# A change to a kernel

A Trainium2 kernel in raw Bass. Each change is traced through the code before it is run; then its result is given, and at the end why.

## The inputs

The reference program's inputs, by name, type and shape:

~~~text
x: float32 [64, 64, 1024]
cond_128: float32 [64, 128]
fside_S_0: float32 [64]
L0_cond_weight: float32 [64, 16, 9]
L0_cond_c_weight: float32 [64, 128]
L0_ffn_gate_w: float32 [1025, 3]
L0_ffn_gate_b: float32 [3]
L0_ffn_w1: float32 [3, 1024, 1024]
L0_ffn_b1: float32 [3, 1024]
L0_ffn_w2: float32 [3, 1024, 1024]
L0_ffn_b2: float32 [3, 1024]
~~~

## The kernel

This version passes the check below. Parts that the changes do not touch are left out, as marked.

~~~python
import concourse.bass as bass
from concourse import mybir
from contextlib import ExitStack
B, C, L = 64, 64, 1024
E, D = 3, 1024
CG, K = 16, 9
NC = 128
P = 128
J = L // 2
TAPS2 = 5
VIS = int(C * 0.3)
SLOTS, FEW = 6, 4
SIXES, FOURS = 20, 3
GROUPS = SIXES + FOURS
NSLOT = SIXES * SLOTS + FOURS * FEW
EARLY = 24
CUTS = (FOURS + 1) ** 2
MOST = -(-B // SLOTS)
ROWS = B + SLOTS
KC = D // P
TT = SLOTS * C // P
N = SLOTS * C
UNITS = 16
RING = 4
XR = 4
def past(n, k):
    return not isinstance(n, int) or n >= k
def size(g):
    return FEW if isinstance(g, int) and g >= SIXES else SLOTS
def slots_before(g):
    return SIXES * SLOTS + (g - SIXES) * FEW if isinstance(g, int) and g >= SIXES else g * SLOTS
def tiles_before(g):
    return (SIXES * SLOTS + (g - SIXES) * FEW) // 2 if isinstance(g, int) and g >= SIXES else g * TT
def fits():
    cuts = [(i, j, FOURS - i - j) for i in range(FOURS + 1) for j in range(FOURS + 1 - i)]
    large = lambda n, f: max(0, -(-(n - FEW * f) // SLOTS))
    return all(any(large(a - SLOTS, cut[0]) + large(b, cut[1]) + large(2 * B - a - b, cut[2]) <= SIXES - 1 for cut in cuts)
               for a in range(-(-2 * EARLY // E), B + 1) for b in range(B - a, B + 1))
assert fits()
def build(nc, x, cond, bias, conv_w, ctx_w, gate_w, gate_b, w1, b1, w2, b2, out):
    f32, f32r, i32 = mybir.dt.float32, mybir.dt.float32r, mybir.dt.int32
    ALU, ACT, AX = mybir.AluOpType, mybir.ActivationFunctionType, mybir.AxisListType
    ds = bass.ds
    ctx, conv_mem = ExitStack(), ExitStack()
    def sb(name, shape, dt=f32, mem=None):
        return (mem or ctx).enter_context(nc.sbuf_tensor(name, shape, dt))
    def sem(name):
        return ctx.enter_context(nc.semaphore(name))
    with ctx:
        h_park = nc.dram_tensor("h_park", (ROWS, P, KC * C), f32, kind="Internal").ap()
        bank = [ctx.enter_context(nc.psum_tensor(f"bank{i}", [P, 512], f32)) for i in range(8)]
        ident = sb("ident", [P, P])
        w_raw = sb("w_raw", [P, RING, 1024])
        w_hi = sb("w_hi", [P, RING, 1024], f32r)
        w_lo = sb("w_lo", [P, RING, 1024], f32r)
        h_raw = sb("h_raw", [P, SLOTS, KC * C])
        h_hi = sb("h_hi", [P, SLOTS, KC * C], f32r)
        h_lo = sb("h_lo", [P, SLOTS, KC * C], f32r)
        traits = sb("traits", [P, E, 4 + 3 * KC])
        b2_all = sb("b2_all", [P, E, D])
        stat = sb("stat", [P, B, 4])
        fold = sb("fold", [P, C])
        before = sb("before", [B, B])
# ... lines 64 to 71 left out
        coefs = sb("coefs", [P, NSLOT // 2])
# ... lines 73 to 76 left out
        route = sb("route", [P, 3120])
# ... lines 78 to 80 left out
        coef_now = sb("coef_now", [P, TT])
        def cb(name, shape, dt=f32):
            return sb(name, shape, dt, conv_mem)
# ... lines 84 to 112 left out
        act_hi = sb("act_hi", [P, KC, N], f32r)
        act_lo = sb("act_lo", [P, KC, N], f32r)
        acc = sb("acc", [P, TT, D])
        s_c, s_cw, s_bias, s_wn, s_gate = sem("s_c"), sem("s_cw"), sem("s_bias"), sem("s_wn"), sem("s_gate")
        s_b1, s_b2, s_gl = sem("s_b1"), sem("s_b2"), sem("s_gl")
        of_group_done, ident_done, consts, zeros_done = sem("of_group_done"), sem("ident_done"), sem("consts"), sem("zeros_done")
        pad_zero, pool_step, spare_rows = sem("pad_zero"), sem("pool_step"), sem("spare_rows")
        blocks_done, blocks_tr, small_tr, small_done, ctx_mm, shift_done, gate_done = (
            sem("blocks_done"), sem("blocks_tr"), sem("small_tr"), sem("small_done"), sem("ctx_mm"), sem("shift_done"), sem("gate_done"))
        dve_step, b1_tr = sem("dve_step"), sem("b1_tr")
        x_in = [sem(f"x_in{i}") for i in range(XR)]
        x_copied = sem("x_copied")
        x_hi_done, x_lo_done, conv_mm, shift_ready = sem("x_hi_done"), sem("x_lo_done"), sem("conv_mm"), sem("shift_ready")
        conv_done, abs_done, logit_done, stat_saved = sem("conv_done"), sem("abs_done"), sem("logit_done"), sem("stat_saved")
        tr_mm, ht_done = sem("tr_mm"), sem("ht_done")
        h_out = [sem(f"h_out{i}") for i in range(2)]
        fold_mm, exp_in, exp_done, pick_in, pick_mm, row_in, row_mm, hot_in, hot_mm, routed, early_routed = (
            sem("fold_mm"), sem("exp_in"), sem("exp_done"), sem("pick_in"), sem("pick_mm"), sem("row_in"), sem("row_mm"), sem("hot_in"), sem("hot_mm"), sem("routed"), sem("early_routed"))
        w_in = [sem(f"w_in{i}") for i in range(RING)]
        h_in = [sem(f"h_in{i}") for i in range(SLOTS)]
        w_hi_done, w_lo_done, unit_mm = sem("w_hi_done"), sem("w_lo_done"), sem("unit_mm")
        h_hi_done, h_lo_done = sem("h_hi_done"), sem("h_lo_done")
        two_done, funcs_done, act_done, act_hi_done, act_lo_done = sem("two_done"), sem("funcs_done"), sem("act_done"), sem("act_hi_done"), sem("act_lo_done")
        traits_now, coef_ready = sem("traits_now"), sem("coef_ready")
        mixed = sem("mixed")
        acc_in, acc_b2, acc_done, acc_out = sem("acc_in"), sem("acc_b2"), sem("acc_done"), sem("acc_out")
        block = ctx.enter_context(nc.Block())
        HOT, ROW, SEL, REST = 1296, 2060, 860, 872
        L1_BANK = 2 * TT
        H_STEPS = {9: (0, 2), 10: (2, 4), 11: (4, 6)}
        H_STEPS_0 = {13: (0, 2), 14: (2, 4), 15: (4, 6)}
        H_EARLY = {B - 3: (0,), B - 2: (1, 2), B - 1: (3, 4, 5)}
        EARLY_AT = EARLY // 4 + 1
        @block.sync
        def _(sp):
            sp.dma_start(w_nat[0:C], conv_w).then_inc(s_wn, 16)
            def conv_step(n, it, j):
                if j is not None:
                    if past(n, XR):
                        sp.wait_ge(x_lo_done, n - XR + 1)
                    sp.dma_start(x_raw[0:C, j, :], x[ds(n, 1)].rearrange("b c l -> (b c) l")).then_inc(x_in[j], 16)
                    sp.dma_start(x_raw[C:P, j, 0:L - 1], x[ds(n, 1), :, 1:L].rearrange("b c l -> (b c) l")).then_inc(x_in[j], 16)
                    if j == XR - 1:
                        sp.dma_start(out[ds(n - j, XR)].rearrange("b c l -> (b c) l"),
                                     x[ds(n - j, XR)].rearrange("b c l -> (b c) l")).then_inc(x_copied, 16)
                if past(n, 4):
                    par = (n if j is None else j) % 2
                    sp.wait_ge(ht_done, n - 3)
                    sp.dma_start(h_park[ds(n - 4, 1)].rearrange("b p n -> (b p) n"), ht[:, par, :]).then_inc(h_out[par], 16)
            conv_step(0, 0, 0)
            conv_step(1, 0, 1)
            for q in range(2):
                sp.dma_start(bias_col[q * C:(q + 1) * C, :], bias.rearrange("(n a) -> n a", a=1)).then_inc(s_bias, 16)
            gate_flat = gate_w.rearrange("(a n) e -> a (n e)", a=1)
            for q in range(2):
                sp.dma_start(gate_row[q * C:(q + 1) * C, 0:E * (D - 1)],
                             gate_flat[:, E * q:E * (q + D - 1)].to_broadcast([C, E * (D - 1)])).then_inc(s_gate, 16)
            conv_step(2, 0, 2)
            conv_step(3, 0, 3)
            sp.dma_start(b1_nat[:, :], b1.rearrange("e (m f) -> (e m) f", f=P)).then_inc(s_b1, 16)
            sp.dma_start(gate_last[:, :], gate_w[D:D + 1, :].to_broadcast([B, E])).then_inc(s_gl, 16)
            sp.dma_start(gate_bias[:, :], gate_b.rearrange("(a e) -> a e", a=1).to_broadcast([B, E])).then_inc(s_gl, 16)
            with sp.Fori(1, B // XR) as it:
                for j in range(XR):
                    conv_step(it * XR + j, it, j)
            def row(g, s):
                return sp.value_load(table[0:1, ds(slots_before(g) + s, 1)], min_val=0, max_val=ROWS - 1)
            def load_h(g):
                for s in range(size(g)):
                    sp.dma_start(h_raw[:, s, :], h_park[ds(row(g, s), 1)].rearrange("b p n -> (b p) n")).then_inc(h_in[s], 16)
            def load_w(e, u):
                if u < 8:
                    src = w1[ds(e, 1), :, u * P:(u + 1) * P].rearrange("e (p k) f -> (e p) k f", k=KC)
                    dst = w_raw[:, u % RING, :].rearrange("p (k f) -> p k f", k=KC)
                else:
                    k, half = (u - 8) % 4, (u - 8) // 4
                    src = w2[ds(e, 1), 2 * k * P:(2 * k + 2) * P, half * 512:(half + 1) * 512].rearrange("e (t p) d -> (e p) t d", p=P)
                    dst = w_raw[:, u % RING, :].rearrange("p (t d) -> p t d", t=2)
                sp.dma_start(dst, src).then_inc(w_in[u % RING], 16)
            sp.wait_ge(early_routed, 2)
            for par in range(2):
                sp.wait_ge(h_out[par], 16 * (EARLY // 2))
            e = sp.value_load(table[0:1, NSLOT:NSLOT + 1], min_val=0, max_val=E - 1)
            load_h(0)
            for u in range(RING):
                load_w(e, u)
                conv_step(B + u, None, None)
            def load_acc(g):
                for s in range(size(g)):
                    sp.dma_start(acc[C * (s % 2):C * (s % 2) + C, s // 2, :],
                                 out[ds(row(g, s), 1)].rearrange("b c l -> (b c) l")).then_inc(acc_in, 16)
            def store_acc(g, cols=slice(0, D)):
                for s in range(size(g)):
                    sp.dma_start(out[ds(row(g, s), 1), :, cols].rearrange("b c l -> (b c) l"),
                                 acc[C * (s % 2):C * (s % 2) + C, s // 2, cols]).then_inc(acc_out, 16)
            def group(g, first=False, last=False):
                e = sp.value_load(table[0:1, ds(g + NSLOT, 1)], min_val=0, max_val=E - 1)
                for u in range(UNITS):
                    unit = g * UNITS + u
                    if past(g, 1) or u >= RING:
                        sp.wait_ge(w_lo_done, unit - RING + 1)
                    if not (first and u < RING):
                        load_w(e, u)
                    if first and u == RING:
                        for i in range(E):
                            sp.dma_start(b2_all[:, i, :], b2[i:i + 1, :].to_broadcast([P, D])).then_inc(s_b2, 16)
                    if first and u == 6:
                        sp.wait_ge(zeros_done, 1)
                        for i in range(SLOTS):
                            sp.dma_start(h_park[B + i], zeros[:, 0:KC * C]).then_inc(spare_rows, 16)
                    if first and u == 8:
                        for i in range(SLOTS * C // P):
                            sp.dma_start(out[B + 2 * i:B + 2 * i + 2].rearrange("b c l -> (b c) l"), zeros[:, :]).then_inc(spare_rows, 16)
                    if u == (12 if first else 6) and not last:
                        if first:
                            sp.wait_ge(h_out[0], 16 * (B // 2))
                            sp.wait_ge(h_out[1], 16 * (B // 2))
                            sp.wait_ge(spare_rows, 16 * (SLOTS * C // P + SLOTS))
                            sp.wait_ge(routed, 2)
                        sp.wait_ge(h_lo_done, slots_before(g + 1))
                        load_h(g + 1)
                    if u == 9 and past(g, 1):
                        sp.wait_ge(acc_done, 2 * tiles_before(g))
                        store_acc(g - 1)
                    if u == 11:
                        if first:
                            sp.wait_ge(x_copied, 16 * (B // XR))
                        if past(g, 1):
                            sp.wait_ge(acc_out, slots_before(g) * 16)
                        load_acc(g)
            group(0, first=True)
# ... lines 244 to 247 left out
            for half in range(2):
                sp.wait_ge(acc_done, 2 * tiles_before(GROUPS) - (1 - half) * FEW // 2)
                store_acc(GROUPS - 1, slice(half * 512, (half + 1) * 512))
            sp.wait_ge(acc_out, (NSLOT + FEW) * 16)
        @block.gpsimd
        def _(pool):
            step = [0]
            def link(ins):
                step[0] += 1
                ins.then_inc(pool_step, 1)
                pool.wait_ge(pool_step, step[0])
            def select(t, fill, base, mult, pattern, cmp=ALU.not_equal):
                link(pool.affine_select(out=t, in_=t, compare_op=cmp, fill=fill, base=base, pattern=pattern, channel_multiplier=mult))
            link(pool.memset(of_group[:, :], 1.0))
# ... lines 262 to 271 left out
            pool.memset(zeros[:, :], 0.0).then_inc(zeros_done, 1)
            def conv_step(n, j):
                if j is not None:
                    if past(n, 2):
                        pool.wait_ge(conv_done, n - 1)
                    pool.tensor_copy(shift_now[:, j % 2:j % 2 + 1], shift[:, ds(n, 1)]).then_inc(shift_ready, 1)
                if past(n, 1):
                    par = ((j or 0) + 1) % 2
                    pool.wait_ge(abs_done, n)
                    pool.wait_ge(logit_done, n)
                    pool.tensor_copy(stat[:, ds(n - 1, 1), :].rearrange("p b k -> p (b k)"), stat_now[:, par, :]).then_inc(stat_saved, 1)
            pool.wait_ge(shift_done, 1)
            for j in range(4):
# ... lines 285 to 304 left out
            link(pool.affine_select(out=rank[:, :].rearrange("p (i j) -> p i j", j=FOURS + 1), in_=rank[:, :].rearrange("p (i j) -> p i j", j=FOURS + 1),
                                    compare_op=ALU.is_ge, fill=0.0, base=FOURS, pattern=two, channel_multiplier=0))
            pool.iota(steps[:, :], [[SLOTS, MOST]], base=0, channel_multiplier=0, **kw).then_inc(consts, 1)
            with pool.Fori(1, B // 4) as it:
                for j in range(4):
                    conv_step(it * 4 + j, j)
            conv_step(B, None)
            def group(g, first=False):
                e = pool.value_load(table[0:1, ds(g + NSLOT, 1)], min_val=0, max_val=E - 1)
                if past(g, 1):
                    pool.wait_ge(funcs_done, g * KC)
                    pool.wait_ge(act_done, g * KC)
                pool.tensor_copy(now[:, :], traits[:, ds(e, 1), :].rearrange("p e k -> p (e k)")).then_inc(traits_now, 1)
                if first:
                    pool.wait_ge(routed, 3)
                if past(g, 1):
                    pool.wait_ge(acc_done, 2 * tiles_before(g))
                pool.tensor_copy(coef_now[:, 0:size(g) // 2], coefs[:, ds(tiles_before(g), size(g) // 2)]).then_inc(coef_ready, 1)
            pool.wait_ge(early_routed, 2)
            group(0, first=True)
            with pool.Fori(1, SIXES) as g:
                group(g)
            for g in range(SIXES, GROUPS):
                group(g)
        @block.scalar
        def _(act):
            act.dma_start(w_nat[C:P], conv_w).then_inc(s_wn, 16)
            act.dma_start(c_nat[:, :], cond).then_inc(s_c, 16)
            for q in range(2):
                act.dma_start(cw_nat[q * C:(q + 1) * C, :], ctx_w).then_inc(s_cw, 16)
            def split_x(n, it, j):
                act.wait_ge(x_in[j], it * 32 + 32)
                if past(n, 2):
                    act.wait_ge(conv_mm, n - 1)
                act.activation(x_hi[:, j % 2, 2:2 + J], x_raw[:, j, 0:L:2], ACT.Copy).then_inc(x_hi_done, 1)
            def conv_step(n, it, j):
                par = (j + 1) % 2
                if past(n, 1):
                    act.wait_ge(conv_mm, n)
                    act.wait_ge(shift_ready, n)
                    if past(n, 3):
                        act.wait_ge(tr_mm, n - 2)
                        act.wait_ge(logit_done, n - 2)
                    act.activation(conv[:, par, :].rearrange("m (k p) -> m k p", k=4), bank[par][:, :].rearrange("m (p k) -> m k p", k=4),
                                   ACT.Identity, bias=shift_now[:, par:par + 1]).then_inc(conv_done, 1)
                if not (isinstance(n, int) and n + 1 >= B):
                    split_x(n + 1, it + (j + 1) // XR, (j + 1) % XR)
                if past(n, 1):
                    act.wait_ge(conv_done, n)
                    if past(n, 3):
                        act.wait_ge(stat_saved, n - 2)
                    act.activation(junk_a[:, par, :], conv[:, par, :], ACT.Abs, accum_out=stat_now[:, par, 3:4]).then_inc(abs_done, 1)
# ... lines 357 to 369 left out
            def split_h(g, s):
                act.wait_ge(h_in[s], g * 16 + 16)
                act.activation(h_hi[:, s, :], h_raw[:, s, :], ACT.Copy).then_inc(h_hi_done, 1)
            def split_w(unit, it4, r):
                act.wait_ge(w_in[r], it4 * 16 + 16)
                if past(unit, RING):
                    act.wait_ge(unit_mm, unit - RING + 1)
                act.activation(w_hi[:, r, :], w_raw[:, r, :], ACT.Copy).then_inc(w_hi_done, 1)
            for n in range(B - XR, B + 1):
                conv_step(n, n // XR, n % XR)
# ... lines 380 to 386 left out
            def group(g, first=False, last=False):
                for u in range(UNITS):
                    m = u - 1
                    if 0 <= m < KC:
                        if m == 0:
                            act.wait_ge(traits_now, g + 1)
                        act.wait_ge(unit_mm, g * UNITS + u)
                        if past(g, 1) or m >= 2:
                            act.wait_ge(act_done, g * KC + m - 1)
                        n, par = size(g) * C, m % 2
                        ps = bank[L1_BANK + par][:, 0:n]
                        act.activation(zz[:, par, 0:n], ps, ACT.Identity, scale=now[:, 2:3], bias=now[:, 4 + KC + m:5 + KC + m])
                        act.activation(th[:, par, 0:n], ps, ACT.Tanh, scale=now[:, 3:4], bias=now[:, 4 + 2 * KC + m:5 + 2 * KC + m]).then_inc(two_done, 1)
                        act.activation(ge[:, par, 0:n], ps, ACT.Gelu, bias=now[:, 4 + m:5 + m]).then_inc(funcs_done, 1)
                    if not (last and u + 3 >= UNITS):
                        split_w(g * UNITS + u + 3, g * 4 + (u + 3) // 4, (u + 3) % 4)
                    if 0 <= m < KC:
                        act.wait_ge(act_done, g * KC + m + 1)
                        act.activation(act_hi[:, m, 0:n], act_f[:, par, 0:n], ACT.Copy).then_inc(act_hi_done, 1)
                    if not last:
                        for s in range(*(H_STEPS_0 if first else H_STEPS).get(u, (0, 0))):
                            if s == 0:
                                act.wait_ge(unit_mm, g * UNITS + KC)
                            if s < size(g + 1):
                                split_h(g + 1, s)
                    if first and u == 7:
                        act.wait_ge(exp_in, 1)
                        act.activation(route[0:B, 192:384], route[0:B, 0:192], ACT.Exp).then_inc(exp_done, 1)
            group(0, first=True)
            with act.Fori(1, SIXES - 1) as g:
                group(g)
            for g in range(SIXES - 1, GROUPS):
                group(g, last=g == GROUPS - 1)
        @block.vector
        def _(dve):
            step = [0]
            def link(ins):
                step[0] += 1
                ins.then_inc(dve_step, 1)
                dve.wait_ge(dve_step, step[0])
            dve.memset(w_blocks[0:C, K:K + 1, :], 0.0)
            dve.memset(w_blocks[C:P, 0:1, :], 0.0)
# ... lines 429 to 443 left out
            def split_x(n, j):
                dve.wait_ge(x_hi_done, n + 1)
                dve.tensor_tensor(x_lo[:, j % 2, 2:2 + J], x_raw[:, j, 0:L:2], x_hi[:, j % 2, 2:2 + J].bitcast(f32),
                                  ALU.subtract).then_inc(x_lo_done, 1)
            def conv_step(n, it, j):
                par = (j + 1) % 2
                if past(n, 2):
                    dve.wait_ge(tr_mm, n - 1)
                    if past(n, 4):
                        dve.wait_ge(h_out[j % 2], it * 32 + (j - 2) // 2 * 16)
                    dve.tensor_copy(ht[:, j % 2, :], bank[2 + j % 2][:, :]).then_inc(ht_done, 1)
                if not (isinstance(n, int) and n + 1 >= B):
                    split_x(n + 1, (j + 1) % XR)
                if past(n, 1) and not (isinstance(n, int) and n > B):
                    dve.wait_ge(conv_done, n)
                    if not past(n, 2):
                        dve.wait_ge(gate_done, 1)
                    if past(n, 3):
                        dve.wait_ge(stat_saved, n - 2)
                    for e in range(E):
                        last = dve.tensor_tensor_reduce(out=junk_l[:, par, e, :], in0=conv[:, par, :], in1=gate[:, e, :], scale=1.0, scalar=0.0,
                                                        op0=ALU.mult, op1=ALU.add, accum_out=stat_now[:, par, e:e + 1])
                    last.then_inc(logit_done, 1)
# ... lines 467 to 471 left out
            dve.wait_ge(s_bias, 32)
            dve.tensor_scalar(shift[:, :], bank[7][:, 0:B], bias_col[:, 0:1], None, ALU.add).then_inc(shift_done, 1)
            r = lambda a, n, rows=B: route[0:rows, a:a + n]
            lge, exe = [r(64 * e, C) for e in range(E)], [r(192 + 64 * e, C) for e in range(E)]
# ... lines 476 to 496 left out
            A = bank[4]
# ... lines 498 to 522 left out
            def early_pairs():
# ... lines 524 to 536 left out
                dve.scalar_tensor_tensor(out=rows[0][b, 0:SLOTS], in0=slot_no[b, 0:SLOTS], scalar=their_slot[b], in1=rel[b, 0:SLOTS],
                                         op0=ALU.is_equal, op1=ALU.mult).then_inc(row_in, 1)
            def early_table():
                link(dve.tensor_scalar(lead, fav[:, 0:1], 0.5, None, ALU.is_lt))
                dve.tensor_tensor(table[0:1, NSLOT:NSLOT + 1], lead[0:1], fav[0:1, 2:3], ALU.add).then_inc(early_routed, 1)
                dve.wait_ge(row_mm, 1)
                dve.tensor_tensor(table[0:1, 0:SLOTS], bank[6][0:1, 0:SLOTS], spare[0:1, 0:SLOTS], ALU.add).then_inc(early_routed, 1)
            def choose_all():
                dve.wait_ge(fold_mm, 2)
                choose(A, B)
                dve.tensor_tensor(rest_sel, sel, early[:, :], ALU.subtract).then_inc(pick_in, 1)
                dve.tensor_scalar(first[:, 0:1], wins[:, 0:1], 0.5, None, ALU.is_lt)
                dve.tensor_scalar(first[:, 1:2], wins[:, 1:2], -0.5, None, ALU.is_lt)
                dve.tensor_scalar(first[:, 2:3], wins[:, 2:3], 1.5, None, ALU.is_gt)
            def plan_groups():
                dve.wait_ge(pick_mm, 2)
                dve.memset(ahead2[:, :, 0:1], 0.0)
# ... lines 554 to 571 left out
                link(last)
                dve.tensor_tensor(table[0:1, NSLOT + 1:NSLOT + GROUPS], ge0[0:1, :], ge1[0:1, :], ALU.add).then_inc(routed, 1)
            def plan_slots():
                place = bank[5][0:B, 8:8 + E]
                dve.tensor_scalar(in_large, own[0:B, 0:E], float(SLOTS), None, ALU.mult)
# ... lines 577 to 585 left out
                for e in range(E):
                    last = dve.scalar_tensor_tensor(out=rows[e], in0=slot_no[:, :], scalar=slot[:, e:e + 1], in1=rel[:, :], op0=ALU.is_equal, op1=ALU.mult)
                last.then_inc(row_in, 1)
                for e in range(E):
                    dve.tensor_scalar(hot[e], slot_no[:, :], slot[:, e:e + 1], None, ALU.is_equal)
            def keep_rows():
                dve.wait_ge(row_mm, 2)
                dve.tensor_tensor(table[0:1, SLOTS:NSLOT], bank[5][0:1, 256 + SLOTS:256 + NSLOT], spare[0:1, SLOTS:NSLOT], ALU.add).then_inc(routed, 1)
            def below_top():
                for e in range(E):
                    last = dve.tensor_scalar(lge[e], A[0:B, 64 * e:64 * e + 64], add[:, e:e + 1], None, ALU.add)
                dve.tensor_tensor(second, sel, first, ALU.subtract)
                link(last)
                link(dve.tensor_tensor(top, lge[0], lge[1], ALU.max))
                link(dve.tensor_tensor(top, top, lge[2], ALU.max))
                for e in range(E):
                    last = dve.tensor_tensor(lge[e], lge[e], top, ALU.subtract)
                last.then_inc(exp_in, 1)
            def weigh():
                dve.wait_ge(exp_done, 1)
                link(dve.tensor_tensor(t0, exe[0], exe[1], ALU.add))
                link(dve.tensor_tensor(t0, t0, exe[2], ALU.add))
                link(dve.reciprocal(t0, t0))
                for e in range(E):
                    last = dve.tensor_tensor(exe[e], exe[e], t0, ALU.mult)
                link(last)
                dve.tensor_tensor(top, exe[0], exe[1], ALU.max)
                link(dve.tensor_tensor(low, exe[0], exe[1], ALU.min))
                dve.tensor_tensor(t1, top, exe[2], ALU.min)
                link(dve.tensor_tensor(v0, top, exe[2], ALU.max))
                link(dve.tensor_tensor(v1, low, t1, ALU.max))
                link(dve.scalar_tensor_tensor(out=rd, in0=v0, scalar=1e-8, in1=v1, op0=ALU.add, op1=ALU.add))
                link(dve.reciprocal(rd, rd))
                dve.tensor_tensor(v0, v0, rd, ALU.mult)
                link(dve.tensor_tensor(v1, v1, rd, ALU.mult))
                for e in range(E):
                    last = dve.tensor_scalar(exe[e], v0, first[:, e:e + 1], None, ALU.mult)
                link(last)
                for e in range(E):
                    for h in range(2):
                        last = dve.scalar_tensor_tensor(out=wt[e][:, C * h:C * h + C], in0=v1, scalar=second[:, e:e + 1], in1=exe[e],
                                                        op0=ALU.mult, op1=ALU.add)
                last.then_inc(hot_in, 1)
            def keep_weights():
                dve.wait_ge(hot_mm, 1)
                cw = bank[5][:, 0:NSLOT].rearrange("p (t h) -> p t h", h=2)
                for h in range(2):
                    last = dve.tensor_copy(coefs[C * h:C * h + C, :], cw[C * h:C * h + C, :, h])
                last.then_inc(routed, 1)
            for j in range(XR):
                conv_step(j, 0, j)
            dve.memset(early[:, :], 0.0)
            dve.memset(early_slot[:, :], 0.0)
            dve.wait_ge(b1_tr, 1)
            for e, trait in enumerate(((1.0, 0.0, 0.0, 1.0), (0.0, 1.0, 0.0, 1.0), (0.0, 0.0, 0.5, 0.5))):
                b1_e = bank[6][:, 2 * P + e * KC:2 * P + (e + 1) * KC]
                for k in range(4):
                    dve.memset(traits[:, e, k:k + 1], trait[k])
# ... lines 644 to 662 left out
            def split_h(g, s):
                dve.wait_ge(h_hi_done, slots_before(g) + s + 1)
                dve.tensor_tensor(h_lo[:, s, :], h_raw[:, s, :], h_hi[:, s, :].bitcast(f32), ALU.subtract).then_inc(h_lo_done, 1)
            def split_w(unit, r):
                dve.wait_ge(w_hi_done, unit + 1)
                dve.tensor_tensor(w_lo[:, r, :], w_raw[:, r, :], w_hi[:, r, :].bitcast(f32), ALU.subtract).then_inc(w_lo_done, 1)
            for n in range(B - XR, B + 2):
                conv_step(n, n // XR, n % XR)
                for s in H_EARLY.get(n, ()):
                    split_h(0, s)
                if B - 1 <= n:
                    split_w(n - B + 1, n - B + 1)
            dve.wait_ge(h_out[0], 16 * (B // 2))
            dve.wait_ge(h_out[1], 16 * (B // 2))
            dve.wait_ge(abs_done, B)
            ROUTER = {1: (choose_all,), 3: (plan_groups,), 4: (plan_slots,), 6: (keep_rows, below_top), 8: (weigh,), 10: (keep_weights,)}
            def finish(g, half):
                for t in range(size(g) // 2):
                    dst = acc[:, t, half * 512:(half + 1) * 512]
                    dve.scalar_tensor_tensor(out=dst, in0=bank[TT * half + t][:, :], scalar=coef_now[:, t:t + 1], in1=dst,
                                             op0=ALU.mult, op1=ALU.add).then_inc(acc_done, 1)
            def group(g, first=False, last=False):
                e = dve.value_load(table[0:1, ds(g + NSLOT, 1)], min_val=0, max_val=E - 1)
                for u in range(UNITS):
                    m, n = u - 1, size(g) * C
                    if u == 0 and past(g, 1):
                        dve.wait_ge(unit_mm, g * UNITS)
                        finish(g - 1, 1)
                    if 0 <= m < KC:
                        par = m % 2
                        if m == 0:
                            dve.wait_ge(traits_now, g + 1)
                        dve.wait_ge(two_done, g * KC + m + 1)
                        if past(g, 1) or m >= 2:
                            dve.wait_ge(act_hi_done, g * KC + m - 1)
                        step_a = dve.scalar_tensor_tensor(out=mix[:, par, 0, 0:n], in0=zz[:, par, 0:n], scalar=now[:, 0:1], in1=th[:, par, 0:n],
                                                          op0=ALU.add, op1=ALU.mult)
                        step_a.then_inc(mixed, 1)
                        dve.wait_ge(mixed, g * 16 + 2 * m + 1)
                        dve.tensor_tensor(mix[:, par, 1, 0:n], mix[:, par, 0, 0:n], zz[:, par, 0:n], ALU.add).then_inc(mixed, 1)
                        dve.wait_ge(mixed, g * 16 + 2 * m + 2)
                        dve.wait_ge(funcs_done, g * KC + m + 1)
                        dve.scalar_tensor_tensor(out=act_f[:, par, 0:n], in0=ge[:, par, 0:n], scalar=now[:, 1:2], in1=mix[:, par, 1, 0:n],
                                                 op0=ALU.mult, op1=ALU.add).then_inc(act_done, 1)
                    if not (last and u + 3 >= UNITS):
                        split_w(g * UNITS + u + 3, (u + 3) % 4)
                    if 0 <= m < KC:
                        dve.wait_ge(act_hi_done, g * KC + m + 1)
                        dve.tensor_tensor(act_lo[:, m, 0:n], act_f[:, par, 0:n], act_hi[:, m, 0:n].bitcast(f32), ALU.subtract).then_inc(act_lo_done, 1)
                    if first:
                        for part in ROUTER.get(u, ()):
                            part()
                    t = u - (10 if first else 8)
                    if 0 <= t < size(g) // 2:
                        if t == 0:
                            dve.wait_ge(acc_in, slots_before(g + 1) * 16)
                            dve.wait_ge(coef_ready, g + 1)
                            dve.wait_ge(s_b2, 48)
                        dve.scalar_tensor_tensor(out=acc[:, t, :], in0=b2_all[:, ds(e, 1), :].rearrange("p e d -> p (e d)"),
                                                 scalar=coef_now[:, t:t + 1], in1=acc[:, t, :], op0=ALU.mult, op1=ALU.add).then_inc(acc_b2, 1)
                    if not last:
                        for s in range(*(H_STEPS_0 if first else H_STEPS).get(u, (0, 0))):
                            if s < size(g + 1):
                                split_h(g + 1, s)
                    if u == 12:
                        dve.wait_ge(unit_mm, g * UNITS + 12)
                        dve.wait_ge(acc_b2, tiles_before(g + 1))
                        finish(g, 0)
            group(0, first=True)
            with dve.Fori(1, SIXES - 1) as g:
                group(g)
            for g in range(SIXES - 1, GROUPS):
                group(g, last=g == GROUPS - 1)
            dve.wait_ge(unit_mm, GROUPS * UNITS)
            finish(GROUPS - 1, 1)
        @block.tensor
        def _(pe):
# ... lines 740 to 750 left out
            pe.matmul(bank[7][:, 0:B], cw_t[:, :], c_t[:, :], start=True, stop=True).then_inc(ctx_mm, 1)
            def conv_step(n, j):
                if j is not None:
                    par = j % 2
                    pe.wait_ge(x_lo_done, n + 1)
                    if past(n, 2):
                        pe.wait_ge(conv_done, n - 1)
                    for d in range(TAPS2):
                        for i, (a, b) in enumerate(((t_hi, x_hi), (t_hi, x_lo), (t_lo, x_hi))):
                            last = pe.matmul(bank[par][:, :], a[:, d, :], b[:, par, d:d + J],
                                             start=(d + i == 0), stop=(d == TAPS2 - 1 and i == 2))
                    last.then_inc(conv_mm, 1)
                if past(n, 1):
                    par = ((j or 0) + 1) % 2
                    pe.wait_ge(conv_done, n)
                    if past(n, 3):
                        pe.wait_ge(ht_done, n - 2)
                    for k in range(4):
                        last = pe.transpose(bank[2 + par][:, k * P:(k + 1) * P], conv[:, par, k * P:(k + 1) * P], ident[:, :])
                    last.then_inc(tr_mm, 1)
            def sums(to, n):
                for e in range(4):
                    last = pe.matmul(to[0:n, 64 * e:64 * e + 64], stat[:, 0:n, e], fold[:, :], start=True, stop=True)
                last.then_inc(fold_mm, 1)
            def count(pairs, n):
                pe.matmul(bank[5][:, 0:E], ones[0:n, :], route[0:n, pairs:pairs + E], start=True, stop=True)
                pe.matmul(bank[5][0:n, 8:8 + E], before[0:n, 0:n], route[0:n, pairs:pairs + E], start=True, stop=True).then_inc(pick_mm, 1)
            for j in range(4):
                conv_step(j, j)
            pe.wait_ge(s_b1, 16)
            pe.transpose(bank[6][:, 2 * P:2 * P + E * KC], b1_nat[:, :], ident[0:E * KC, 0:E * KC]).then_inc(b1_tr, 1)
            with pe.Fori(1, EARLY_AT) as it:
                for j in range(4):
                    conv_step(it * 4 + j, j)
            for j in range(4):
# ... lines 786 to 789 left out
                if j == 2:
                    pe.wait_ge(pick_in, 1)
                    count(SEL, EARLY)
                conv_step(EARLY_AT * 4 + j, j)
            pe.wait_ge(row_in, 1)
            pe.matmul(bank[6][:, 0:SLOTS], ones[0:EARLY, :], route[0:EARLY, ROW:ROW + SLOTS], start=True, stop=True).then_inc(row_mm, 1)
            with pe.Fori(EARLY_AT + 1, B // 4) as it:
                for j in range(4):
                    conv_step(it * 4 + j, j)
            conv_step(B, None)
            def weigh():
                pe.wait_ge(hot_in, 1)
                for e in range(E):
                    last = pe.matmul(bank[5][:, 0:NSLOT], route[0:B, 912 + P * e:912 + P * (e + 1)],
                                     route[0:B, HOT + NSLOT * e:HOT + NSLOT * (e + 1)], start=(e == 0), stop=(e == E - 1))
                last.then_inc(hot_mm, 1)
            def group(g, first=False):
                for u in range(UNITS):
                    if first and u == 1:
                        pe.wait_ge(stat_saved, B)
                        sums(bank[4], B)
                    if first and u == 3:
                        pe.wait_ge(pick_in, 2)
                        count(REST, B)
                    if first and u == 6:
                        pe.wait_ge(row_in, 2)
                        for e in range(E):
                            at = ROW + NSLOT * e
                            last = pe.matmul(bank[5][:, 256:256 + NSLOT], ones[:, :], route[0:B, at:at + NSLOT], start=(e == 0), stop=(e == E - 1))
                        last.then_inc(row_mm, 1)
                    if first and u == 10:
                        weigh()
                    if first and u == 12:
                        pe.wait_ge(routed, 3)
                    pe.wait_ge(w_lo_done, g * UNITS + u + 1)
                    if u < KC:
                        if u == 0:
                            pe.wait_ge(h_lo_done, slots_before(g + 1))
                        if past(g, 1) or u >= 2:
                            pe.wait_ge(funcs_done, g * KC + u - 1)
                        w = u % RING
                        for k in range(KC):
                            for i, (a, b) in enumerate(((w_hi, h_hi), (w_hi, h_lo), (w_lo, h_hi))):
                                last = pe.matmul(bank[L1_BANK + u % 2][:, 0:size(g) * C], a[:, w, k * P:(k + 1) * P], b[:, 0:size(g), k * C:(k + 1) * C],
                                                 start=(k + i == 0), stop=(k == KC - 1 and i == 2))
                    else:
                        half, pair, w = (u - 8) // 4, (u - 8) % 4, u % RING
                        if u in (8, 12) and past(g, 1):
                            pe.wait_ge(acc_done, tiles_before(g - 1 + half) + tiles_before(g))
                        if half == 0:
                            pe.wait_ge(act_lo_done, g * KC + 2 * pair + 2)
                        for f in range(2):
                            k = 2 * pair + f
                            for t in range(size(g) // 2):
                                for i, (a, b) in enumerate(((act_hi, w_hi), (act_hi, w_lo), (act_lo, w_hi))):
                                    last = pe.matmul(bank[TT * half + t][:, :], a[:, k, t * P:(t + 1) * P], b[:, w, f * 512:(f + 1) * 512],
                                                     start=(k + i == 0), stop=(k == KC - 1 and i == 2))
                    last.then_inc(unit_mm, 1)
# ... lines 848 to 852 left out
_INS = ["x", "cond_128", "fside_S_0", "L0_cond_weight", "L0_cond_c_weight", "L0_ffn_gate_w", "L0_ffn_gate_b",
        "L0_ffn_w1", "L0_ffn_b1", "L0_ffn_w2", "L0_ffn_b2"]
def kernel(**inputs):
# ... lines 856 to 861 left out
    for name in _INS:
        a = _np.ascontiguousarray(inputs[name])
        arrays[f"in_{name}_dram"] = a
        args.append(nc.dram_tensor(f"in_{name}_dram", a.shape, _mybir.dt.from_np(a.dtype), kind="ExternalInput").ap())
    args.append(nc.dram_tensor("out_0_dram", (ROWS, C, L), _mybir.dt.float32, kind="ExternalOutput").ap())
# ... lines 867 to 870 left out
~~~

## The check

Each version is built for the chip and then run in the instruction-level simulator with its race detector on. The run must end, and the outputs must be finite and agree with the reference within bounds. A version can fail by a data race, a semaphore race, a deadlock, NaN or inf, wrong values, a read of memory that it has not written, or a refusal by the build. The simulator fills memory that was never written with NaN and refuses most reads of bytes that still belong to an earlier tile.

## Change 1, to the kernel above

~~~diff
--- before.py
+++ after.py
@@ -119,7 +119,7 @@
         pad_zero, pool_step, spare_rows = sem("pad_zero"), sem("pool_step"), sem("spare_rows")
         blocks_done, blocks_tr, small_tr, small_done, ctx_mm, shift_done, gate_done = (
             sem("blocks_done"), sem("blocks_tr"), sem("small_tr"), sem("small_done"), sem("ctx_mm"), sem("shift_done"), sem("gate_done"))
-        dve_step, b1_tr = sem("dve_step"), sem("b1_tr")
+        dve_step, b1_tr, scores_in = sem("dve_step"), sem("b1_tr"), sem("scores_in")
         x_in = [sem(f"x_in{i}") for i in range(XR)]
         x_copied = sem("x_copied")
         x_hi_done, x_lo_done, conv_mm, shift_ready = sem("x_hi_done"), sem("x_lo_done"), sem("conv_mm"), sem("shift_ready")
@@ -141,7 +141,7 @@
         L1_BANK = 2 * TT
         H_STEPS = {9: (0, 2), 10: (2, 4), 11: (4, 6)}
         H_STEPS_0 = {13: (0, 2), 14: (2, 4), 15: (4, 6)}
-        H_EARLY = {B - 3: (0,), B - 2: (1, 2), B - 1: (3, 4, 5)}
+        H_EARLY = {B - 4: (0,), B - 3: (1,), B - 2: (2, 3), B - 1: (4, 5)}
         EARLY_AT = EARLY // 4 + 1
         @block.sync
         def _(sp):
@@ -172,7 +172,7 @@
             sp.dma_start(b1_nat[:, :], b1.rearrange("e (m f) -> (e m) f", f=P)).then_inc(s_b1, 16)
             sp.dma_start(gate_last[:, :], gate_w[D:D + 1, :].to_broadcast([B, E])).then_inc(s_gl, 16)
             sp.dma_start(gate_bias[:, :], gate_b.rearrange("(a e) -> a e", a=1).to_broadcast([B, E])).then_inc(s_gl, 16)
-            with sp.Fori(1, B // XR) as it:
+            with sp.Fori(1, B // XR - 1) as it:
                 for j in range(XR):
                     conv_step(it * XR + j, it, j)
             def row(g, s):
@@ -194,6 +194,8 @@
                 sp.wait_ge(h_out[par], 16 * (EARLY // 2))
             e = sp.value_load(table[0:1, NSLOT:NSLOT + 1], min_val=0, max_val=E - 1)
             load_h(0)
+            for j in range(XR):
+                conv_step(B - XR + j, B // XR - 1, j)
             for u in range(RING):
                 load_w(e, u)
                 conv_step(B + u, None, None)
@@ -316,6 +318,9 @@
                     pool.wait_ge(act_done, g * KC)
                 pool.tensor_copy(now[:, :], traits[:, ds(e, 1), :].rearrange("p e k -> p (e k)")).then_inc(traits_now, 1)
                 if first:
+                    for s in range(SLOTS):
+                        pool.wait_ge(h_hi_done, SLOTS + s + 1)
+                        pool.tensor_tensor(h_lo[:, s, :], h_raw[:, s, :], h_hi[:, s, :].bitcast(f32), ALU.subtract).then_inc(h_lo_done, 1)
                     pool.wait_ge(routed, 3)
                 if past(g, 1):
                     pool.wait_ge(acc_done, 2 * tiles_before(g))
@@ -409,7 +414,19 @@
                                 act.wait_ge(unit_mm, g * UNITS + KC)
                             if s < size(g + 1):
                                 split_h(g + 1, s)
-                    if first and u == 7:
+                    if first and u == 6:
+                        act.wait_ge(pick_in, 2)
+                        for e in range(E):
+                            score_out = act.activation(route[0:B, C * e:C * e + C], bank[4][0:B, C * e:C * e + C], ACT.Identity,
+                                                       bias=route[0:B, 388 + e:389 + e])
+                        score_out.then_inc(scores_in, 1)
+                    if first and u == 13:
+                        act.wait_ge(hot_mm, 1)
+                        cw = bank[7][:, 0:NSLOT].rearrange("p (t h) -> p t h", h=2)
+                        for h in range(2):
+                            kept = act.activation(coefs[C * h:C * h + C, :], cw[C * h:C * h + C, :, h], ACT.Copy)
+                        kept.then_inc(routed, 1)
+                    if first and u == 10:
                         act.wait_ge(exp_in, 1)
                         act.activation(route[0:B, 192:384], route[0:B, 0:192], ACT.Exp).then_inc(exp_done, 1)
             group(0, first=True)
@@ -592,10 +609,8 @@
                 dve.wait_ge(row_mm, 2)
                 dve.tensor_tensor(table[0:1, SLOTS:NSLOT], bank[5][0:1, 256 + SLOTS:256 + NSLOT], spare[0:1, SLOTS:NSLOT], ALU.add).then_inc(routed, 1)
             def below_top():
-                for e in range(E):
-                    last = dve.tensor_scalar(lge[e], A[0:B, 64 * e:64 * e + 64], add[:, e:e + 1], None, ALU.add)
                 dve.tensor_tensor(second, sel, first, ALU.subtract)
-                link(last)
+                dve.wait_ge(scores_in, 1)
                 link(dve.tensor_tensor(top, lge[0], lge[1], ALU.max))
                 link(dve.tensor_tensor(top, top, lge[2], ALU.max))
                 for e in range(E):
@@ -626,12 +641,6 @@
                         last = dve.scalar_tensor_tensor(out=wt[e][:, C * h:C * h + C], in0=v1, scalar=second[:, e:e + 1], in1=exe[e],
                                                         op0=ALU.mult, op1=ALU.add)
                 last.then_inc(hot_in, 1)
-            def keep_weights():
-                dve.wait_ge(hot_mm, 1)
-                cw = bank[5][:, 0:NSLOT].rearrange("p (t h) -> p t h", h=2)
-                for h in range(2):
-                    last = dve.tensor_copy(coefs[C * h:C * h + C, :], cw[C * h:C * h + C, :, h])
-                last.then_inc(routed, 1)
             for j in range(XR):
                 conv_step(j, 0, j)
             dve.memset(early[:, :], 0.0)
@@ -675,7 +684,8 @@
             dve.wait_ge(h_out[0], 16 * (B // 2))
             dve.wait_ge(h_out[1], 16 * (B // 2))
             dve.wait_ge(abs_done, B)
-            ROUTER = {1: (choose_all,), 3: (plan_groups,), 4: (plan_slots,), 6: (keep_rows, below_top), 8: (weigh,), 10: (keep_weights,)}
+            B2_STEPS, B2_STEPS_0 = {8: (0,), 9: (1,), 10: (2,)}, {14: (0,), 15: (1, 2)}
+            ROUTER = {2: (choose_all,), 7: (plan_groups,), 8: (plan_slots,), 9: (below_top,), 10: (keep_rows,), 11: (weigh,)}
             def finish(g, half):
                 for t in range(size(g) // 2):
                     dst = acc[:, t, half * 512:(half + 1) * 512]
@@ -712,19 +722,19 @@
                     if first:
                         for part in ROUTER.get(u, ()):
                             part()
-                    t = u - (10 if first else 8)
-                    if 0 <= t < size(g) // 2:
-                        if t == 0:
-                            dve.wait_ge(acc_in, slots_before(g + 1) * 16)
-                            dve.wait_ge(coef_ready, g + 1)
-                            dve.wait_ge(s_b2, 48)
-                        dve.scalar_tensor_tensor(out=acc[:, t, :], in0=b2_all[:, ds(e, 1), :].rearrange("p e d -> p (e d)"),
-                                                 scalar=coef_now[:, t:t + 1], in1=acc[:, t, :], op0=ALU.mult, op1=ALU.add).then_inc(acc_b2, 1)
-                    if not last:
-                        for s in range(*(H_STEPS_0 if first else H_STEPS).get(u, (0, 0))):
+                    for t in (B2_STEPS_0 if first else B2_STEPS).get(u, ()):
+                        if t < size(g) // 2:
+                            if t == 0:
+                                dve.wait_ge(acc_in, slots_before(g + 1) * 16)
+                                dve.wait_ge(coef_ready, g + 1)
+                                dve.wait_ge(s_b2, 48)
+                            dve.scalar_tensor_tensor(out=acc[:, t, :], in0=b2_all[:, ds(e, 1), :].rearrange("p e d -> p (e d)"),
+                                                     scalar=coef_now[:, t:t + 1], in1=acc[:, t, :], op0=ALU.mult, op1=ALU.add).then_inc(acc_b2, 1)
+                    if not (first or last):
+                        for s in range(*H_STEPS.get(u, (0, 0))):
                             if s < size(g + 1):
                                 split_h(g + 1, s)
-                    if u == 12:
+                    if u == (15 if first else 12):
                         dve.wait_ge(unit_mm, g * UNITS + 12)
                         dve.wait_ge(acc_b2, tiles_before(g + 1))
                         finish(g, 0)
@@ -800,7 +810,7 @@
             def weigh():
                 pe.wait_ge(hot_in, 1)
                 for e in range(E):
-                    last = pe.matmul(bank[5][:, 0:NSLOT], route[0:B, 912 + P * e:912 + P * (e + 1)],
+                    last = pe.matmul(bank[7][:, 0:NSLOT], route[0:B, 912 + P * e:912 + P * (e + 1)],
                                      route[0:B, HOT + NSLOT * e:HOT + NSLOT * (e + 1)], start=(e == 0), stop=(e == E - 1))
                 last.then_inc(hot_mm, 1)
             def group(g, first=False):
@@ -808,18 +818,21 @@
                     if first and u == 1:
                         pe.wait_ge(stat_saved, B)
                         sums(bank[4], B)
-                    if first and u == 3:
+                    if first and u == 7:
                         pe.wait_ge(pick_in, 2)
                         count(REST, B)
-                    if first and u == 6:
+                    if first and u == 10:
                         pe.wait_ge(row_in, 2)
                         for e in range(E):
                             at = ROW + NSLOT * e
                             last = pe.matmul(bank[5][:, 256:256 + NSLOT], ones[:, :], route[0:B, at:at + NSLOT], start=(e == 0), stop=(e == E - 1))
                         last.then_inc(row_mm, 1)
-                    if first and u == 10:
+                    if first and u == 13:
                         weigh()
                     if first and u == 12:
+                        pe.wait_ge(routed, 2)
+                        pe.wait_ge(scores_in, 1)
+                    if first and u == 15:
                         pe.wait_ge(routed, 3)
                     pe.wait_ge(w_lo_done, g * UNITS + u + 1)
                     if u < KC:
~~~

### Trace

1. The hunks, in order.
 - New semaphore `scores_in`.
 - `H_EARLY` spreads the group-0 splits over n = 60..63.
 - `sp.Fori(1, B // XR - 1)` stops at n = 59, and n = 60..63 are issued after `load_h(0)`.
 - Pool, in group 0, computes `h_lo` for group 1 (six slots) between `traits_now` and `routed >= 3`.
 - ACT, in group 0: at u=6 it writes `route[0:B, 0:192]` from `bank[4]`; at u=13 it writes `coefs` from `bank[7]`; the Exp moves from u=7 to u=10.
 - DVE: `below_top` loses its score ops, `keep_weights` goes, `ROUTER` is re-timed, bias steps of group 0 go to u=14/15, `finish(0, 0)` goes to u=15, and group-0 `split_h(1, s)` is dropped.
 - PE: `weigh` targets `bank[7]` at u=13, count is at u=7, rows at u=10, and the waits are at u=12 and u=15.

2. SP reorder. Does SP now wait for something that needs x of sample 60? `early_routed` 2 comes from the early pairs, whose PE parts lie around n = 28..31. The row matmul stands right after those steps. Samples up to 59 are already issued. `h_out[par] >= 16 * (EARLY // 2)` = 192, and stores through n = 59 give 28 per parity, 448. Both are reachable. `x_copied` still gets 16 DMAs, the last at n=63.

3. Conv tail. SP conv_step(60) waits `x_lo_done` 57 and `ht_done` 57, the latter from DVE n=58. DVE n=60 waits `h_out[0] >= 15*32 - 16 = 464` = 29 stores (samples 0..56 even), the last being SP conv_step(60). Then DVE does `split_h(0,0)`, needing `h_hi_done` 1, and `load_h(0)` was issued before. Lines 380 to 386 of ACT are left out. If ACT splits slot 0 only after its n=61 step, that step needs `conv_mm` 61, `tr_mm` 59 and `logit_done` 59, none of which asks for DVE n=61. No cycle either way. `load_w(e,1)` follows `ht_done` 61, from DVE n=62; that matches the former order.

4. `choose_all` at DVE u=2 waits `fold_mm` 2, issued by PE at u=1 before unit 1. Its `rest_sel` op raises `pick_in` to 2. ACT u=6 waits that, so its read of `bank[4]` follows the DVE's reads in `choose`; two engines on one PSUM bank at once would be a collision by the Trainium skill, and this wait keeps them apart. The inside of `choose` is left out, but the increment stands after its call.

5. Bias of the scores: `route[0:B, 388 + e:389 + e]` against the former `add[:, e:e + 1]`. The definition of `add` is left out; 388 lies past `exe`, which ends at 384. Whether plan_groups or plan_slots use columns 0..191 as scratch between u=7 and u=8 is unseen as well. No printed line contradicts either. Output `C * e` equals `lge[e]` at 64*e. ACT reading PSUM and writing SBUF with a [64,1] bias is legal.

6. `below_top` at DVE u=9. The removed `link(last)` protected `lge`; `dve.wait_ge(scores_in, 1)` replaces it, with the increment on the third ACT op. `second` is next read in `weigh`, after several links. Then `exp_in`; ACT u=10 takes it, `exp_done`, and DVE u=11 `weigh`. ACT u=10 first runs split_w(13), which needs `unit_mm` 10 (PE unit 9), so no cycle. DVE u=10 split_w(13) needs only that ACT split, done before Exp.

7. Plan chain. PE u=7: `pick_in` 2, count into `bank[5]`, `pick_mm` 2; DVE u=7 plan_groups, `routed` 1; DVE u=8 plan_slots, `row_in` 2; PE u=10 rows into `bank[5]`, `row_mm` 2; DVE u=10 keep_rows, `routed` 2. The printed `bank[5]` read in plan_slots is named as `place`, and PE writes the bank again only after `row_in` 2, the increment that follows. Does DVE u=8 block PE before u=10? PE units 8 and 9 need `w_lo_done` 9 and 10, from split_w(8) and (9) at DVE u=5 and 6, and `act_lo_done` 2 and 4. They run.

8. Bank reuse. PE u=12 starts banks 3, 4, 5. `routed` 2 closes `bank[5]` and `scores_in` closes `bank[4]`. At u=13 `bank[7]` gets `weigh`: was ACT finished with unit 7's result there? u=11 waits `act_lo_done` 8, which follows `act_hi_done` 8, `act_done` 8 and `funcs_done` 8. The ACT read of `bank[7]` ends before `routed` 3, which PE awaits at u=15, before group 1's unit 1 rewrites it. Width is 132 columns, inside one bank.

9. `routed` now has increments from DVE, DVE, ACT. Could ACT's come second and satisfy SP's wait for 2? ACT waits `hot_mm`, PE waits `hot_in`, and `hot_in` is raised in DVE u=11 after keep_rows at u=10. Order is forced. `coefs` is written through `cw[..., h]`, both halves before the increment; Pool reads after `routed` 3.

10. Pool splits. Pool waits `h_hi_done` 7..12. The first comes from ACT split_h(1,0) at u=13, behind `unit_mm` 8, so PE has finished reading group 0's `h_lo`. `h_lo_done`: six from DVE, and `load_h(1)` waits for 6, so Pool's are 7..12. DVE's first next one (group 2) needs ACT behind `unit_mm` 24, that is, after PE's wait for 12. No confusion of increments. `h_raw` is reloaded only after 12. Operands are SBUF, two inputs at the same partitions, no PSUM; the f32r output was made by the same form on DVE, and the Trainium skill does not give a bar for Pool.

11. Does the late `coef_ready` lock up? DVE u=14 waits `coef_ready` 1; Pool gives it after `h_hi_done` 12 and `routed` 3. ACT u=13 does split_w(16), two h splits, then `hot_mm`. SP's load_h(1) needs `routed` 2 and `h_lo_done` 6: met by DVE u=10. ACT u=15 needs split_w(18): `unit_mm` 15, so PE unit 14 with `w_lo_done` 15, from DVE u=11. SP loads unit 18 after `w_lo_done` 15. DVE u=14 split_w(17) precedes its wait. Thus ACT reaches slots 4 and 5 without DVE passing u=14, and Pool releases it.

12. DVE u=15: split_w(18), bias steps t=1,2, then `acc_b2` 3 and `finish(0, 0)`. PE group 1 u=8 waits `acc_done` 3, so banks 0..2 are safe. `finish(0, 1)` at group 1 u=0 waits `unit_mm` 16, and PE u=15's `w_lo_done` 16 came at DVE u=12. PE group 1 u=0 needs `h_lo_done` 12, from Pool. A middle group g=5 keeps t = u-8 and finish at 12; final groups with size 4 use t=0,1 only, as formerly.

13. Weighing. Printed lines show every moved read behind a wait, and the longest new chain (step 11) drains. The riskiest access is the ACT write to `route[0:B, 0:192]` with its bias at column 388, ordered by `act.wait_ge(pick_in, 2)`; its unseen layout and scratch use remain the main doubt, followed by Pool's f32r output. A pass is forecast.

Verdict before the run: it passes the check (chance of passing: 83 in 100).

### Result

The version deadlocked.

~~~text
DeadlockException: Deadlock detected!
simulate(): machine quiescent with 24 timeline(s) still parked — deadlock:
  core 0 I-2464: parked on SemWait { wait: SyncWait { sync_type: semaphore, id: 166, ant_name: Some("h_hi_done"), wait_mode: sem_ge_imm, wait_value: Some(7), wait_reg: None }, receive_overhead_ns: 35 }
  core 0 I-2860: parked on SemWait { wait: SyncWait { sync_type: semaphore, id: 154, ant_name: Some("w_in1"), wait_mode: sem_ge_imm, wait_value: Some(64), wait_reg: None }, receive_overhead_ns: 4 }
  core 0 I-4130: parked on SemWait { wait: SyncWait { sync_type: semaphore, id: 163, ant_name: Some("w_hi_done"), wait_mode: sem_ge_imm, wait_value: Some(14), wait_reg: None }, receive_overhead_ns: 7 }
[cut]
~~~

## Trying a fix

ACT is parked on `w_in1` >= 64, which is `split_w(13)` at its u=10 (3*16+16), and DVE on `w_hi_done` >= 14, the same unit at its u=10. Pool's wait for `h_hi_done` 7 is downstream. SP loads unit 12, then waits for `routed` 2 in the u=12 block before it can load unit 13. Change 1 moved `keep_rows`, which gives that count, from DVE u=6 to u=10, where it stands after `split_w(13)`. Thus `load_w(e, 13)`, the ACT split, the DVE split and `routed` 2 form a cycle. SP must issue unit 13 before that wait, so the block moves to u=13. Running `keep_rows` at DVE u=9 would also do, but the SP line leaves the re-timed `ROUTER` intact. PE's `routed` 2 wait at u=12 holds back none of these loads.

~~~diff
--- before.py
+++ after.py
@@ -226,5 +226,5 @@
                         for i in range(SLOTS * C // P):
                             sp.dma_start(out[B + 2 * i:B + 2 * i + 2].rearrange("b c l -> (b c) l"), zeros[:, :]).then_inc(spare_rows, 16)
-                    if u == (12 if first else 6) and not last:
+                    if u == (13 if first else 6) and not last:
                         if first:
                             sp.wait_ge(h_out[0], 16 * (B // 2))
~~~

Unit 13 is loaded after `w_lo_done` 10, so both splits run and `keep_rows` gives `routed` 2. Unit 14 is first needed at u=11 of ACT and DVE, and nothing that leads to that count stands behind either. `load_h(1)` still precedes the ACT splits at u=13, and Pool then reaches `coef_ready`. No count or space changes. The remaining risk is a fault later in group 0, in the weights through `bank[7]` or Pool's splits, which the first run never reached. Chance of passing: 87 in 100.

The patched version passed the check.

The run confirms the cycle over unit 13: with the block at u=13 the version ends and passes the simulator's check; the patched version was not run on a chip. The patch cures the fault. It gives up only that group 0 issues `load_h(1)` behind `load_w(e, 13)` instead of ahead of it. Running `keep_rows` at DVE u=9, the other place named, was not run and is not proven.

## Why change 1 failed

The rule is from the code: a wait must not precede, on its own queue, an instruction that leads to the signal it waits for. In the passing kernel `keep_rows` at u=6 stood behind `split_w(9)`, whose load SP issues at u=9, before its stop at u=12. A chip would hang too, as the Trainium skill has DMA waits held on the issuing sequencer and the ScalarE and VectorE queues strict FIFO.

The trace in hindsight. Step 11 fails: "SP's load_h(1) needs `routed` 2 and `h_lo_done` 6: met by DVE u=10." It assumed that DVE gets through u=10 without asking what SP had issued by then. Step 6 prepared the error: "split_w(13), which needs `unit_mm` 10 (PE unit 9), so no cycle" counts one of two waits and drops `act.wait_ge(w_in[r], it4 * 16 + 16)`. Step 7 checked the splits of units 8 and 9 against PE, but not that of unit 13, which stands ahead of `keep_rows`.

Step 13's claim that the longest chain drains falls with this. The waits counted in steps 2 and 3 recount correctly, and the doubts that step 13 ranked highest, the route layout and Pool's f32r output, did not fail the patched version.

To carry over. When a signal's producer moves to a later trip of a software-pipelined loop, list every wait ahead of it on its own engine, DMA arrivals included, and check that the queue waiting for the signal issues, ahead of that wait, those of the loads that are its own; here the split three units ahead needed a load behind the wait.
